# A change to a kernel

A Trainium2 kernel in raw Bass. Each change is traced through the code before it is run; then its result is given, and at the end why.

## The inputs

From the reference program:

~~~python
kernel_name = 'mk_lm_tower_d1_tok_ids1024_r4_3a3f6a'
~~~

The reference program's inputs, by name, type and shape:

~~~text
x: int32 [4, 512]
L0_tok_W: float32 [50257, 256]
L0_attn_Wq: float32 [256, 256]
L0_attn_bq: float32 [256]
L0_attn_Wk: float32 [256, 256]
L0_attn_bk: float32 [256]
L0_attn_Wv: float32 [256, 256]
L0_attn_bv: float32 [256]
L0_attn_Wo: float32 [256, 256]
L0_attn_bo: float32 [256]
L0_ffn_W_qkv: float32 [256, 768]
L0_ffn_b_qkv: float32 [768]
L0_ffn_W_gate: float32 [256, 8]
L0_ffn_b_gate: float32 [8]
L0_ffn_W_experts: float32 [8, 256, 256]
L0_ffn_b_experts: float32 [8, 256]
~~~

## The kernel

This version passes the check below. Parts that the changes do not touch are left out, as marked.

~~~python
from contextlib import ExitStack
import numpy as np
import concourse.bass as bass
from concourse import mybir
F32 = mybir.dt.float32
BF16 = mybir.dt.bfloat16
I32 = mybir.dt.int32
U32 = mybir.dt.uint32
ALU = mybir.AluOpType
ACT = mybir.ActivationFunctionType
AX = mybir.AxisListType
P = 128
B = 4
T = 512
NT = T // P
D = 256
NC = D // P
H = 16
HD = D // H
G = 4
GH = H // G
E = 8
TOP_K = 2
PARTS = 3
Q_PART = [0, 0, 1, 1, 0, 2]
K_PART = [0, 1, 0, 1, 2, 0]
NB = len(Q_PART)
SHIFT_ROW = NB * HD
# ... lines 29 to 35 stand in the diff
TWO_ONES = float(np.array([0x3F803F80], np.uint32).view(np.float32)[0])
# ... lines 37 to 52 stand in the diff
        def sb(name, shape, dt=F32):
            return ctx.enter_context(nc.sbuf_tensor(name, shape, dt))
        def sem(name):
            return ctx.enter_context(nc.semaphore(name))
# ... lines 57 to 60 left out
        h2 = sb("h2", [P, NT, D])
        y = h2
        xn = [sb(f"xn{k}", [P, NT, D]) for k in (0, 1)]
        xT = [sb(f"xT{k}", [P, NC, T]) for k in (0, 1)]
        w_q = sb("w_q", [P, NC, D])
        w_k = sb("w_k", [P, NC, D])
        w_v = sb("w_v", [P, NC, D])
        w_o = sb("w_o", [P, NC, D])
        w_qkv = sb("w_qkv", [P, NC, 3 * D])
        w_gate = sb("w_gate", [P, NC, E])
        w_exp = sb("w_exp", [P, NC, E, D])
        qk_bias = [sb(f"qk_bias{k}", [P, 2, NC]) for k in (0, 1)]
        v_bias = [sb(f"v_bias{k}", [P, D]) for k in (0, 1)]
        o_bias = sb("o_bias", [P, D])
        gate_bias = sb("gate_bias", [P, E])
        exp_bias = sb("exp_bias", [E, D])
        parts = [sb(f"parts{k}", [P, 4, PARTS, T], BF16) for k in (0, 1)]
        rest = [sb(f"rest{k}", [P, 2, T]) for k in (0, 1)]
        QS = [sb(f"QS{k}", [P, H, T], BF16) for k in (0, 1)]
        KS = [sb(f"KS{k}", [P, H, T], BF16) for k in (0, 1)]
        VS = [sb(f"VS{k}", [P, NT, H, VW]) for k in (0, 1)]
        prob = sb("prob", [P, 2, GH, T])
        OT = sb("OT", [P, T])
        AO = xn[FULL]
        AOT = xT[FULL]
# ... lines 86 to 90 left out
        ident = sb("ident", [P, P])
# ... lines 92 to 94 left out
        stats = sb("stats", [P, NT, 6])
# ... lines 96 to 109 left out
        combT = prob[0:E, 1, 0, :]
        before = sb("before", [P, E, E])
        rank = sb("rank", [P, NT, E])
        comb = sb("comb", [P, NT, E])
        SC = [ctx.enter_context(nc.psum_tensor(f"SC{i}", [P, T], F32)) for i in (0, 1)]
        ST = ctx.enter_context(nc.psum_tensor("ST", [P, 4, T], F32))
        OB = ctx.enter_context(nc.psum_tensor("OB", [P, T], F32))
# ... lines 117 to 122 stand in the diff
        s_gather = sem("other_rows_gathered")
        s_w = sem("qkv_weights_loaded")
        s_w2 = sem("other_weights_loaded")
        s_const = sem("constants_set")
        s_zero = sem("zeros_set")
        s_ones = sem("ones_set")
        s_stats = both("stats")
# ... lines 130 to 133 left out
        s_xn = both("xn")
        s_xT_ps = both("xT_in_psum")
        s_xT = both("xT")
        s_qk_ps = both("qk_in_psum")
        s_part1 = both("part1")
        s_rest = both("rest")
        s_part2 = both("part2")
        s_part3 = both("part3")
        s_v_ps = both("v_in_psum")
        s_v = both("v")
# ... lines 144 to 150 left out
        s_shT = both("shiftT")
# ... lines 152 to 158 left out
        s_norm = both("group_normalised")
        s_hb = sem("bo_added")
        s_ao_ps = sem("AO_turned")
        s_ao = sem("AOT")
        s_wo_ps = sem("projected")
        s_h2 = sem("h2")
        s_gate_ps = sem("gate_in_psum")
        s_gs = sem("gate_steps")
        s_gexp = sem("gate_exp")
        s_comb = sem("comb")
        s_comb_ps = sem("comb_turned")
        s_combT = sem("combT")
        s_eb_ps = sem("expert_bias_in_psum")
        s_y0 = sem("y_begun")
        s_moe_ps = sem("expert_in_psum")
        s_moe = sem("expert_added")
        s_yadd = sem("attention_added")
        s_out = sem("output_written")
        GATE_STEPS = 9
# ... lines 178 to 241 left out
        def _(pool):
# ... lines 243 to 265 left out
            pool.affine_select(out=before[:, :, :], in_=before[:, :, :], compare_op=ALU.is_gt, fill=0.0,
                               base=0, pattern=[[1, E], [-1, E]], channel_multiplier=0).then_inc(s_const, 1)
# ... lines 268 to 274 left out
            def third_part(kind, b, i):
                pool.wait_ge(s_part2[kind], at(b, 4, i + 1))
                pool.tensor_tensor(parts[kind][:, i, 2, :], rest[kind][:, i % 2, :], parts[kind][:, i, 1, :],
                                   ALU.subtract).then_inc(s_part3[kind], 1)
            def add_bo(b):
                pool.wait_ge(s_xn[LOCAL], at(b, NT, NT))
                for t in range(NT):
                    pool.tensor_tensor(h[:, b * NT + t, :], h[:, b * NT + t, :], o_bias[:, :], ALU.add)\
                        .then_inc(s_hb, 1)
# ... lines 284 to 292 stand in the diff
                    add_bo(b + 1)
                for g in range(G):
                    pool.wait_ge(s_norm[FULL], at(b, G, g + 1))
                    pool.wait_ge(s_moe, at(b, NT * E, NT * E))
                    part = y[:, :, g * GH * HD:(g + 1) * GH * HD]
                    pool.tensor_tensor(part, part, AF[:, :, :], ALU.add).then_inc(s_yadd, 1)
# ... lines 299 to 304 left out
            add_bo(0)
            with pool.Fori(0, B - 1) as b:
                row(b, True)
# ... lines 308 to 326 stand in the diff
                    act.wait_ge(s_shrow[kind], at(b, 32 * G, 32 * g))
                act.copy(shiftT[kind][:, :], X_bf[0:2 * GH, 0:T]).then_inc(s_shT[kind], 1)
            def copy_OT(kind, b, g):
                act.wait_ge(s_pv[kind], at(b, UNITS, NT * (g + 1)))
                if g > 0:
                    act.wait_ge(s_OT_ps[kind], at(b, G, g))
                elif kind == FULL:
                    act.wait_ge(s_OT_ps[LOCAL], at(b, G, G))
                act.copy(OT[:, :], OB[:, :]).then_inc(s_OT[kind], 1)
            def exps(kind, b, u):
# ... lines 337 to 341 left out
                for e in range(EXPS[kind]):
                    n = EXPS[kind] * u + e
                    act.wait_ge(s_st_ps[kind], at(b, EXPS[kind] * UNITS, n + 1))
                    if kind == FULL:
                        dst, src = prob[:, slot, 2 * e:2 * e + 2, :], ST[:, 2 * e:2 * e + 2, :]
                    else:
                        w = 2 * P if u % NT < NT - 1 else P
                        dst, src = prob[:, slot, :, 0:w], ST_local[:, 4 * slot:4 * slot + 4, 0:w]
                    act.activation(dst, src, ACT.Exp, scale=SCALE).then_inc(s_prob[kind], 1)
# ... lines 351 to 386 stand in the diff
                row(b, True)
# ... lines 388 to 397 stand in the diff
                dve.tensor_tensor(mean[kind][:, :], mean_e, mean_o, ALU.add).then_inc(s_join[kind], 1)
                dve.tensor_tensor(var[kind][:, :], sq_e, sq_o, ALU.add).then_inc(s_join[kind], 1)
                dve.wait_ge(s_join[kind], at(b, 4, 3))
                dve.scalar_tensor_tensor(out=apart[:, :], in0=apart[:, :], scalar=0.25, in1=apart[:, :],
                                         op0=ALU.mult, op1=ALU.mult).then_inc(s_join[kind], 1)
                dve.tensor_scalar(mean[kind][:, :], mean[kind][:, :], 0.5, None, ALU.mult).then_inc(s_mv[kind], 1)
                dve.wait_ge(s_join[kind], at(b, 4, 4))
                dve.scalar_tensor_tensor(out=var[kind][:, :], in0=var[kind][:, :], scalar=1.0 / D, in1=apart[:, :],
                                         op0=ALU.mult, op1=ALU.add).then_inc(s_mv[kind], 1)
            def norm_apply(kind, b):
                dve.wait_ge(s_rstd[kind], at(b, 1, 1))
                for t in range(NT):
# ... lines 410 to 432 stand in the diff
                dve.wait_ge(s_sc_ps[kind], at(b, n * H, k + 1))
                if kind == FULL:
                    dve.tensor_reduce(neg_max[FULL][:, i, head:head + 1], SC[k % 2][:, :], AX.X, ALU.max,
                                      negate=True).then_inc(s_max[kind], 1)
                else:
                    dve.tensor_reduce(neg_max[LOCAL][:, 2 * i:2 * i + 2, head],
                                      SC[k % 2][:, :].rearrange("p (w k) -> p w k", w=2), AX.X, ALU.max,
                                      negate=True).then_inc(s_max[kind], 1)
                if (k + 1) % (n * GH) == 0:
                    g = head // GH
                    own = neg_max[kind][:, :, g * GH:(g + 1) * GH]
                    dve.wait_ge(s_max[kind], at(b, n * H, k + 1))
                    if g > 0:
                        dve.wait_ge(s_shT_ps[kind], at(b, G, g))
                    dve.tensor_copy(shift[kind][:, :, 0:GH], own).then_inc(s_sh1[kind], 1)
                    dve.wait_ge(s_sh1[kind], at(b, G, g + 1))
                    dve.tensor_tensor(shift[kind][:, :, GH:2 * GH], own, shift[kind][:, :, 0:GH], ALU.subtract)\
                        .then_inc(s_sh[kind], 1)
            def normalise(kind, b, g):
                dve.wait_ge(s_OT_ps[kind], at(b, G, g + 1))
                o = X[:, :].rearrange("p (t i v) -> p t i v", t=NT, i=GH)
                dve.reciprocal(rden[:, :, :], o[:, :, :, HD]).then_inc(s_rden[kind], 1)
                dve.wait_ge(s_rden[kind], at(b, G, g + 1))
                if kind == FULL and g > 0:
                    dve.wait_ge(s_yadd, at(b, G, g))
                dst = AF[:, :, :] if kind == FULL else AO[:, :, g * GH * HD:(g + 1) * GH * HD]
                for t in range(NT):
                    last = dve.tensor_tensor(dst[:, t, :].rearrange("p (i d) -> p i d", i=GH), o[:, t, :, 0:HD],
                                             rden[:, t, :].unsqueeze(2).to_broadcast([P, GH, HD]), ALU.mult)
# ... lines 462 to 486 stand in the diff
                by_e = gexp[:, :, :].unsqueeze(3).to_broadcast([P, NT, E, E])
                by_j = gexp[:, :, :].unsqueeze(2).to_broadcast([P, NT, E, E])
                dve.tensor_tensor(above[:, :, :, :], by_j, by_e, ALU.is_gt)
                step(dve.tensor_tensor(equal[:, :, :, :], by_j, by_e, ALU.is_equal), 5)
                step(dve.tensor_tensor(equal[:, :, :, :], equal[:, :, :, :],
                                       before[:, :, :].unsqueeze(1).to_broadcast([P, NT, E, E]), ALU.mult), 6)
                step(dve.tensor_tensor(above[:, :, :, :], above[:, :, :, :], equal[:, :, :, :], ALU.add), 7)
                step(dve.tensor_reduce(rank[:, :, :], above[:, :, :, :], AX.X, ALU.add), 8)
                step(dve.scalar_tensor_tensor(out=rank[:, :, :], in0=rank[:, :, :], scalar=TOP_K - 0.5,
# ... lines 496 to 518 stand in the diff
                    leave_rest(LOCAL, b + 1, 0)
                    leave_rest(LOCAL, b + 1, 1)
                dve.wait_ge(s_hb, at(b, NT, NT))
                dve.wait_ge(s_out, at(b, 16, 1))
# ... lines 523 to 562 stand in the diff
            with dve.Fori(0, B - 1) as b:
                row(b, True)
            row(B - 1, False)
# ... lines 566 to 598 stand in the diff
                if k >= 2:
# ... lines 600 to 606 stand in the diff
                bank = SC[k % 2]
                if kind == FULL:
                    pe.matmul(bank[:, :], QS[FULL][0:SHIFT_ROW, head, i * P:(i + 1) * P], KS[FULL][0:SHIFT_ROW, head, :],
                              start=True, stop=True).then_inc(s_sc_ps[FULL], 1)
                    return
                for w in (2 * i, 2 * i + 1):
# ... lines 613 to 623 left out
                    mm = pe.matmul(bank[:, o + P:o + 2 * P], ident_bf[:, :], mask_q[:, :], start=False,
                                   stop=(w % 2 == 1), skip_group_check=True)
                mm.then_inc(s_sc_ps[LOCAL], 1)
            def turn_shift(kind, b, g):
                pe.wait_ge(s_sh[kind], at(b, G, g + 1))
                for t in range(NT):
                    mm = pe.transpose(X_bf[0:2 * GH, t * P:(t + 1) * P], shift[kind][:, t, :], ident_bf[:, :])
                mm.then_inc(s_shT_ps[kind], 1)
            def scores(kind, b, u, e):
# ... lines 633 to 636 left out
                if kind == FULL:
# ... lines 638 to 641 left out
                    for i in (2 * e, 2 * e + 1):
                        head = g * GH + i
                        mm = pe.matmul(ST[:, i, :], KS[FULL][0:KROWS, head, keys], QS[FULL][0:KROWS, head, :],
# ... lines 645 to 650 left out
                for i in range(GH):
                    head = g * GH + i
                    bank = ST_local[:, 4 * (u % 2) + i, :]
                    pe.matmul(bank[:, 0:w], KS[LOCAL][0:KROWS, head, keys], QS[LOCAL][0:KROWS, head, kt * P:kt * P + w],
                              start=(i % 2 == 0), stop=False, skip_group_check=True)
                    mm = pe.matmul(bank[:, 0:P], ident_bf[:, :], mask_k[:, :], start=False, stop=(i % 2 == 1),
                                   skip_group_check=True)
                mm.then_inc(s_st_ps[LOCAL], 1)
            def times_v(kind, b, u, half=0):
# ... lines 660 to 663 left out
                if kt == 0:
                    if g > 0:
                        pe.wait_ge(s_OT[kind], at(b, G, g))
                    elif kind == FULL:
                        pe.wait_ge(s_y0, at(b, 2, 1))
# ... lines 669 to 671 left out
                for i in range(GH):
                    mm = pe.matmul(OB[VW * i:VW * (i + 1), columns], VS[kind][:, kt, g * GH + i, :],
                                   prob[:, u % 2, i, source], start=(kt == 0 and half == 0),
                                   stop=(kt == NT - 1), skip_group_check=True)
                if kind == LOCAL or half == 1:
                    mm.then_inc(s_pv[kind], 1)
            def turn_O(kind, b, g):
                pe.wait_ge(s_OT[kind], at(b, G, g + 1))
                for t in range(NT):
                    mm = pe.transpose(X[:, t * P:(t + 1) * P], OT[:, t * P:(t + 1) * P], ident[:, :])
                mm.then_inc(s_OT_ps[kind], 1)
            def slots(kind, b, more):
# ... lines 684 to 707 stand in the diff
                        row_scores(*step)
                    if u > 0 and kind == FULL:
# ... lines 710 to 808 stand in the diff
_INS = ['x', 'L0_tok_W', 'L0_attn_Wq', 'L0_attn_bq', 'L0_attn_Wk', 'L0_attn_bk', 'L0_attn_Wv', 'L0_attn_bv',
        'L0_attn_Wo', 'L0_attn_bo', 'L0_ffn_W_qkv', 'L0_ffn_b_qkv', 'L0_ffn_W_gate', 'L0_ffn_b_gate',
        'L0_ffn_W_experts', 'L0_ffn_b_experts']
# ... lines 812 to 827 left out
~~~

## The check

Each version is built for the chip and then run in the instruction-level simulator with its race detector on. The run must end, and the outputs must be finite and agree with the reference within bounds. A version can fail by a data race, a semaphore race, a deadlock, NaN or inf, wrong values, a read of memory that it has not written, or a refusal by the build. The simulator fills memory that was never written with NaN and refuses most reads of bytes that still belong to an earlier tile.

## Change 1, to the kernel above

~~~diff
--- before.py
+++ after.py
@@ -29,7 +29,7 @@
 KROWS = SHIFT_ROW + 2
 VW = 32
 UNITS = G * NT
-LEAD = 7
+LEAD = (7, 6)
 EPS = 1e-5
 NEG = -1.0e38
 SCALE = float(HD) ** -0.5
@@ -37,16 +37,21 @@
 LOCAL, FULL = 0, 1
 SMAX_TILES = (2, 4)
 EXPS = (1, 2)
-BEHIND = [0] * NT + [2, 2, 3] * 4
+PAIRS = NT * E // 4
+BESIDE = [0, 0, 0, 0, 4, 6, 6, 6, 2]
+BIAS_PAIR = 2
+FIRST_SHIFT = 2
 def at(b, per_batch, k):
     return b * per_batch + k
-def qk_bank(kind, i):
-    return (i + 2) % 4 if kind == LOCAL else i
+def expert_bank(s):
+    return 2 * (s // E) + s % 2, s % E // 2, (s + 2) % 4
 def ahead_of(kind, b, u, more):
-    if u + LEAD < H:
-        return [(kind, b, SMAX_TILES[kind] * (u + LEAD) + i) for i in range(SMAX_TILES[kind])]
+    head = u + LEAD[kind]
+    if head < H:
+        return [(kind, b, SMAX_TILES[kind] * head + i) for i in range(SMAX_TILES[kind])]
     if kind == FULL and more:
-        return [(LOCAL, b + 1, SMAX_TILES[LOCAL] * (u + LEAD - H) + i) for i in range(SMAX_TILES[LOCAL])]
+        first, end = (-(-SMAX_TILES[LOCAL] * LEAD[LOCAL] * (head - H + j) // LEAD[FULL]) for j in (0, 1))
+        return [(LOCAL, b + 1, k) for k in range(first, end)]
     return []
 def tower(nc, x, tok_w, wq, bq, wk, bk, wv, bv, wo, bo, wqkv, bqkv, wg, bg, wexp, bexp, out):
     with ExitStack() as ctx:
@@ -117,6 +122,8 @@
         X = ctx.enter_context(nc.psum_tensor("X", [P, T], F32))
         X_bf = X[:, :].bitcast(BF16)
         ST_local = ST[:, :, :].rearrange("p a (i w) -> p (a i) w", i=2)
+        xT_bank = [[SC[0][:, :], SC[1][:, :]], [ST[:, 0, :], ST[:, 1, :]]]
+        qk_bank = [[SC[0][:, :], SC[1][:, :], ST[:, 2, :], ST[:, 3, :]], [ST[:, i, :] for i in (2, 3, 0, 1)]]
         scratch = [nc.dram_tensor(f"scratch{k}", [4, P, PARTS, T], BF16).ap() for k in (0, 1)]
         s_ids = sem("ids_loaded")
         s_first = sem("first_rows_gathered")
@@ -284,9 +291,12 @@
             def row(b, more):
                 if more:
                     inv_std(LOCAL, b + 1)
-                    for i in range(4):
+                    for i in (0, 1):
                         third_part(LOCAL, b + 1, i)
                 inv_std(FULL, b)
+                if more:
+                    for i in (2, 3):
+                        third_part(LOCAL, b + 1, i)
                 for i in range(4):
                     third_part(FULL, b, i)
                 if more:
@@ -308,19 +318,16 @@
             row(B - 1, False)
         @block.scalar
         def _(act):
-            def turn_x(kind, b):
-                for c in range(NC):
-                    act.wait_ge(s_xT_ps[kind], at(b, NC, c + 1))
-                    act.copy(xT[kind][:, c, :], (ST[:, c, :] if kind == LOCAL else SC[c][:, :]))\
-                        .then_inc(s_xT[kind], 1)
-            def two_parts(kind, b, m):
-                for i in (2 * m, 2 * m + 1):
-                    act.wait_ge(s_qk_ps[kind], at(b, 4, i + 1))
-                    act.activation(parts[kind][:, i, 0, :], ST[:, qk_bank(kind, i), :], ACT.Identity,
-                                   bias=qk_bias[kind][:, i % 2, m:m + 1]).then_inc(s_part1[kind], 1)
-                for i in (2 * m, 2 * m + 1):
-                    act.wait_ge(s_rest[kind], at(b, 4, i + 1))
-                    act.copy(parts[kind][:, i, 1, :], rest[kind][:, i % 2, :]).then_inc(s_part2[kind], 1)
+            def first_part(kind, b, i):
+                act.wait_ge(s_qk_ps[kind], at(b, 4, i + 1))
+                act.activation(parts[kind][:, i, 0, :], qk_bank[kind][i], ACT.Identity,
+                               bias=qk_bias[kind][:, i % 2, i // 2:i // 2 + 1]).then_inc(s_part1[kind], 1)
+            def second_part(kind, b, i):
+                act.wait_ge(s_rest[kind], at(b, 4, i + 1))
+                act.copy(parts[kind][:, i, 1, :], rest[kind][:, i % 2, :]).then_inc(s_part2[kind], 1)
+            def copy_AO(b, c):
+                act.wait_ge(s_ao_ps, at(b, NC, c + 1))
+                act.copy(AOT[:, c, :], ST[:, c, :]).then_inc(s_ao, 1)
             def copy_shift(kind, b, g):
                 act.wait_ge(s_shT_ps[kind], at(b, G, g + 1))
                 if g > 0:
@@ -351,36 +358,48 @@
             def slots(kind, b, more):
                 for u in range(UNITS):
                     exps(kind, b, u)
-                    if u % 4 == 1 and u < 12:
+                    if u % 4 == 1 + kind and u < 12:
                         copy_shift(kind, b, u // 4 + 1)
-                    if u == 13 and kind == FULL and more:
+                    if u == 14 and kind == FULL and more:
                         copy_shift(LOCAL, b + 1, 0)
                     if u % 4 == 0 and u > 0:
                         copy_OT(kind, b, u // 4 - 1)
                 copy_OT(kind, b, G - 1)
             def row(b, more):
                 slots(LOCAL, b, more)
-                if more:
-                    turn_x(LOCAL, b + 1)
-                    two_parts(LOCAL, b + 1, 0)
+                copy_AO(b, 0)
+                if more:
+                    first_part(LOCAL, b + 1, 0)
+                    first_part(LOCAL, b + 1, 1)
+                copy_AO(b, 1)
+                if more:
+                    second_part(LOCAL, b + 1, 0)
+                    second_part(LOCAL, b + 1, 1)
+                    first_part(LOCAL, b + 1, 2)
+                    first_part(LOCAL, b + 1, 3)
                 for c in range(NC):
-                    act.wait_ge(s_ao_ps, at(b, NC, c + 1))
-                    act.copy(AOT[:, c, :], SC[c][:, :]).then_inc(s_ao, 1)
-                if more:
-                    two_parts(LOCAL, b + 1, 1)
-                turn_x(FULL, b)
-                for m in range(NC):
-                    two_parts(FULL, b, m)
+                    act.wait_ge(s_xT_ps[FULL], at(b, NC, c + 1))
+                    act.copy(xT[FULL][:, c, :], xT_bank[FULL][c]).then_inc(s_xT[FULL], 1)
+                if more:
+                    second_part(LOCAL, b + 1, 2)
+                    second_part(LOCAL, b + 1, 3)
                 act.wait_ge(s_gs, at(b, GATE_STEPS, 3))
                 act.activation(gexp[:, :, :], logit[:, :, :], ACT.Exp).then_inc(s_gexp, 1)
+                for m in range(NC):
+                    first_part(FULL, b, 2 * m)
+                    first_part(FULL, b, 2 * m + 1)
+                    second_part(FULL, b, 2 * m)
+                    second_part(FULL, b, 2 * m + 1)
                 act.wait_ge(s_comb_ps, at(b, 1, 1))
                 act.copy(combT[:, :], X[0:E, :]).then_inc(s_combT, 1)
                 copy_shift(FULL, b, 0)
                 slots(FULL, b, more)
             act.wait_ge(s_w, 16 * QK_LOADS)
-            turn_x(LOCAL, 0)
             for m in range(NC):
-                two_parts(LOCAL, 0, m)
+                first_part(LOCAL, 0, 2 * m)
+                first_part(LOCAL, 0, 2 * m + 1)
+                second_part(LOCAL, 0, 2 * m)
+                second_part(LOCAL, 0, 2 * m + 1)
             copy_shift(LOCAL, 0, 0)
             act.wait_ge(s_w2, 16 * OTHER_LOADS)
             with act.Fori(0, B - 1) as b:
@@ -388,10 +407,10 @@
             row(B - 1, False)
         @block.vector
         def _(dve):
-            def norm_stats(kind, b):
-                for t in range(NT):
-                    src = h[:, b * NT + t, :] if kind == LOCAL else h2[:, t, :]
-                    dve.bn_stats(stats[:, t, :], src).then_inc(s_stats[kind], 1)
+            def row_stats(kind, b, t):
+                src = h[:, b * NT + t, :] if kind == LOCAL else h2[:, t, :]
+                dve.bn_stats(stats[:, t, :], src).then_inc(s_stats[kind], 1)
+            def mean_var(kind, b):
                 dve.wait_ge(s_stats[kind], at(b, NT, NT))
                 mean_e, sq_e, mean_o, sq_o = (stats[:, :, j] for j in (1, 2, 4, 5))
                 dve.tensor_tensor(apart[:, :], mean_e, mean_o, ALU.subtract).then_inc(s_join[kind], 1)
@@ -410,23 +429,24 @@
                     src = h[:, b * NT + t, :] if kind == LOCAL else h2[:, t, :]
                     dve.tensor_scalar(xn[kind][:, t, :], src, mean[kind][:, t:t + 1], rstd[kind][:, t:t + 1],
                                       ALU.subtract, ALU.mult).then_inc(s_xn[kind], 1)
-            def leave_rest(kind, b, m):
-                for i in (2 * m, 2 * m + 1):
-                    dve.wait_ge(s_part1[kind], at(b, 4, i + 1))
-                    if m > 0:
-                        dve.wait_ge(s_part3[kind], at(b, 4, i - 1))
-                    dve.scalar_tensor_tensor(out=rest[kind][:, i % 2, :], in0=ST[:, qk_bank(kind, i), :],
-                                             scalar=qk_bias[kind][:, i % 2, m:m + 1],
-                                             in1=parts[kind][:, i, 0, :], op0=ALU.add, op1=ALU.subtract)\
-                        .then_inc(s_rest[kind], 1)
-            def store_v(kind, b):
-                for j in range(2):
-                    dve.wait_ge(s_v_ps[kind], at(b, 2, j + 1))
-                    src = ST[:, 2 + j, :] if kind == LOCAL else SC[j][:, :]
-                    dve.tensor_tensor(VS[kind][:, 2 * j:2 * j + 2, :, 0:HD],
-                                      src.rearrange("p (t n d) -> p t n d", t=2, n=H),
-                                      v_bias[kind][:, :].rearrange("p (o n d) -> p o n d", o=1, n=H)
-                                      .to_broadcast([P, 2, H, HD]), ALU.add).then_inc(s_v[kind], 1)
+            def copy_x(b):
+                for c in range(NC):
+                    dve.wait_ge(s_xT_ps[LOCAL], at(b, NC, c + 1))
+                    dve.tensor_copy(xT[LOCAL][:, c, :], xT_bank[LOCAL][c]).then_inc(s_xT[LOCAL], 1)
+            def leave_rest(kind, b, i):
+                dve.wait_ge(s_part1[kind], at(b, 4, i + 1))
+                if i >= 2:
+                    dve.wait_ge(s_part3[kind], at(b, 4, i - 1))
+                dve.scalar_tensor_tensor(out=rest[kind][:, i % 2, :], in0=qk_bank[kind][i],
+                                         scalar=qk_bias[kind][:, i % 2, i // 2:i // 2 + 1],
+                                         in1=parts[kind][:, i, 0, :], op0=ALU.add, op1=ALU.subtract)\
+                    .then_inc(s_rest[kind], 1)
+            def store_v(kind, b, j):
+                dve.wait_ge(s_v_ps[kind], at(b, 2, j + 1))
+                dve.tensor_tensor(VS[kind][:, 2 * j:2 * j + 2, :, 0:HD],
+                                  SC[j][:, :].rearrange("p (t n d) -> p t n d", t=2, n=H),
+                                  v_bias[kind][:, :].rearrange("p (o n d) -> p o n d", o=1, n=H)
+                                  .to_broadcast([P, 2, H, HD]), ALU.add).then_inc(s_v[kind], 1)
             def maxima(kind, b, k):
                 n = SMAX_TILES[kind]
                 head, i = k // n, k % n
@@ -462,25 +482,35 @@
                 last.then_inc(s_norm[kind], 1)
             def slots(kind, b, more):
                 for u in range(UNITS):
-                    if u % 4 == 2 and u >= 6:
-                        normalise(kind, b, u // 4 - 1)
+                    if u % 4 == 2 - 2 * kind and u >= 6:
+                        normalise(kind, b, u // 4 - 1 - kind)
                     for step in ahead_of(kind, b, u, more):
                         maxima(*step)
                     if kind == LOCAL and more and u == 9:
-                        norm_stats(LOCAL, b + 1)
-                    if kind == LOCAL and more and u == 12:
+                        for t in range(NT):
+                            row_stats(LOCAL, b + 1, t)
+                        mean_var(LOCAL, b + 1)
+                    if kind == LOCAL and more and u == 11:
                         norm_apply(LOCAL, b + 1)
-                normalise(kind, b, G - 1)
-            def gate(b):
+                    if kind == LOCAL and more and u == 13:
+                        copy_x(b + 1)
+                for g in range(G - 1 - kind, G):
+                    normalise(kind, b, g)
+            def gate_step(b, ins, k):
+                ins.then_inc(s_gs, 1)
+                dve.wait_ge(s_gs, at(b, GATE_STEPS, k))
+            def gate_logits(b):
                 def step(ins, k):
-                    ins.then_inc(s_gs, 1)
-                    dve.wait_ge(s_gs, at(b, GATE_STEPS, k))
+                    gate_step(b, ins, k)
                 dve.wait_ge(s_gate_ps, at(b, 1, 1))
                 step(dve.tensor_tensor(logit[:, :, :], X[:, 0:NT * E].rearrange("p (t e) -> p t e", t=NT),
                                        gate_bias[:, :].unsqueeze(1).to_broadcast([P, NT, E]), ALU.add), 1)
                 step(dve.tensor_reduce(neg_top[:, :], logit[:, :, :], AX.X, ALU.max, negate=True), 2)
                 step(dve.tensor_tensor(logit[:, :, :], logit[:, :, :],
                                        neg_top[:, :].unsqueeze(2).to_broadcast([P, NT, E]), ALU.add), 3)
+            def gate_weights(b):
+                def step(ins, k):
+                    gate_step(b, ins, k)
                 dve.wait_ge(s_gexp, at(b, 1, 1))
                 step(dve.tensor_reduce(gden[:, :], gexp[:, :, :], AX.X, ALU.add), 4)
                 dve.reciprocal(grec[:, :], gden[:, :])
@@ -496,23 +526,26 @@
                                               in1=gexp[:, :, :], op0=ALU.is_lt, op1=ALU.mult), 9)
                 dve.tensor_tensor(comb[:, :, :], rank[:, :, :],
                                   grec[:, :].unsqueeze(2).to_broadcast([P, NT, E]), ALU.mult).then_inc(s_comb, 1)
-            def begin_y(b):
+            def add_biases(b, n):
+                dve.wait_ge(s_moe, at(b, NT * E, n))
                 for j in range(2):
                     dve.wait_ge(s_eb_ps, at(b, 2, j + 1))
                     src = (OB, X)[j][:, :].rearrange("p (t n) -> p t n", t=2)
-                    dve.tensor_tensor(y[:, 2 * j:2 * j + 2, :], src, h2[:, 2 * j:2 * j + 2, :], ALU.add)\
+                    dve.tensor_tensor(y[:, 2 * j:2 * j + 2, :], src, y[:, 2 * j:2 * j + 2, :], ALU.add)\
                         .then_inc(s_y0, 1)
-            def add_experts(b, s):
-                t, j = s // 4, s % 4
-                dve.wait_ge(s_moe_ps, at(b, NT * E // 2, s + 1))
-                for e in (2 * j, 2 * j + 1):
-                    if e == 0:
-                        dve.wait_ge(s_y0, at(b, 2, 2))
-                    else:
-                        dve.wait_ge(s_moe, at(b, NT * E, t * E + e))
-                    dve.scalar_tensor_tensor(out=y[:, t, :], in0=ST[:, j, (e % 2) * D:(e % 2 + 1) * D],
-                                             scalar=comb[:, t, e:e + 1], in1=y[:, t, :],
-                                             op0=ALU.mult, op1=ALU.add).then_inc(s_moe, 1)
+            def add_expert(b, n):
+                s = 2 * (n // 4) + n % 2
+                t, j, bank = expert_bank(s)
+                e = 2 * j + n % 4 // 2
+                if n % 4 < 2:
+                    dve.wait_ge(s_moe_ps, at(b, NT * E // 2, s + 1))
+                if n == 4 * BIAS_PAIR:
+                    dve.wait_ge(s_y0, at(b, 2, 2))
+                elif n % (2 * E) >= 2:
+                    dve.wait_ge(s_moe, at(b, NT * E, n - 1))
+                dve.scalar_tensor_tensor(out=y[:, t, :], in0=ST[:, bank, (e % 2) * D:(e % 2 + 1) * D],
+                                         scalar=comb[:, t, e:e + 1], in1=y[:, t, :],
+                                         op0=ALU.mult, op1=ALU.add).then_inc(s_moe, 1)
             def row(b, more):
                 slots(LOCAL, b, more)
                 if more:
@@ -523,40 +556,61 @@
                 for j in range(2):
                     dve.wait_ge(s_wo_ps, at(b, 2, j + 1))
                     dve.tensor_tensor(h2[:, 2 * j:2 * j + 2, :],
-                                      SC[j][:, :].rearrange("p (t n) -> p t n", t=2),
+                                      ST[:, j, :].rearrange("p (t n) -> p t n", t=2),
                                       h[:, bass.ds(b * NT + 2 * j, 2), :], ALU.add).then_inc(s_h2, 1)
-                dve.wait_ge(s_h2, at(b, 2, 2))
-                norm_stats(FULL, b)
+                    dve.wait_ge(s_h2, at(b, 2, j + 1))
+                    row_stats(FULL, b, 2 * j)
+                    row_stats(FULL, b, 2 * j + 1)
+                mean_var(FULL, b)
+                if more:
+                    store_v(LOCAL, b + 1, 0)
                 norm_apply(FULL, b)
                 if more:
-                    store_v(LOCAL, b + 1)
-                leave_rest(FULL, b, 0)
-                leave_rest(FULL, b, 1)
-                store_v(FULL, b)
-                gate(b)
-                begin_y(b)
+                    leave_rest(LOCAL, b + 1, 2)
+                    leave_rest(LOCAL, b + 1, 3)
+                    store_v(LOCAL, b + 1, 1)
+                gate_logits(b)
+                for i in range(4):
+                    leave_rest(FULL, b, i)
+                gate_weights(b)
+                for j in range(2):
+                    store_v(FULL, b, j)
                 k = 0
-                for n, behind in enumerate(BEHIND):
-                    add_experts(b, n)
-                    for _ in range(behind):
-                        maxima(FULL, b, k)
-                        k += 1
+                for q in range(PAIRS + 1):
+                    if q == BIAS_PAIR + 1:
+                        add_biases(b, 4 * (q - 1))
+                    adds = range(4 * (q - 1), 4 * q) if q > 0 else range(0)
+                    for i in range(max(len(adds), BESIDE[q])):
+                        if q == PAIRS and i < len(adds):
+                            add_expert(b, adds[i])
+                        if i < BESIDE[q] and q < PAIRS:
+                            maxima(FULL, b, k)
+                            k += 1
+                        if q < PAIRS and i < len(adds):
+                            add_expert(b, adds[i])
+                for i in range(BESIDE[PAIRS]):
+                    maxima(FULL, b, k)
+                    k += 1
                 slots(FULL, b, more)
             def set_ones(k):
                 dve.memset(KS[k][SHIFT_ROW:KROWS, :, :].bitcast(F32), TWO_ONES).then_inc(s_ones, 1)
                 dve.memset(VS[k][:, :, :, HD + 1:VW], 0.0).then_inc(s_ones, 1)
                 dve.memset(VS[k][:, :, :, HD:HD + 1], 1.0).then_inc(s_ones, 1)
             dve.memset(apart[:, :], 0.0).then_inc(s_out, 1)
+            set_ones(LOCAL)
             dve.wait_ge(s_first, 16 * NT)
-            norm_stats(LOCAL, 0)
+            for t in range(NT):
+                row_stats(LOCAL, 0, t)
+            mean_var(LOCAL, 0)
             norm_apply(LOCAL, 0)
-            set_ones(LOCAL)
+            copy_x(0)
             dve.wait_ge(s_w, 16 * QK_LOADS)
-            leave_rest(LOCAL, 0, 0)
-            leave_rest(LOCAL, 0, 1)
-            store_v(LOCAL, 0)
+            for i in range(4):
+                leave_rest(LOCAL, 0, i)
+            for j in range(2):
+                store_v(LOCAL, 0, j)
             set_ones(FULL)
-            for k in range(LEAD * SMAX_TILES[LOCAL]):
+            for k in range(LEAD[LOCAL] * SMAX_TILES[LOCAL]):
                 maxima(LOCAL, 0, k)
             dve.wait_ge(s_gather, 16 * NT * (B - 1))
             dve.wait_ge(s_w2, 16 * OTHER_LOADS)
@@ -566,33 +620,30 @@
         @block.tensor
         def _(pe):
             def turn_x(kind, b):
-                pe.wait_ge(s_xn[kind], at(b, NT, NT))
+                for t in range(NT):
+                    pe.wait_ge(s_xn[kind], at(b, NT, t + 1))
+                    for c in range(NC):
+                        mm = pe.transpose(xT_bank[kind][c][:, t * P:(t + 1) * P], xn[kind][:, t, c * P:(c + 1) * P],
+                                          ident[:, :])
+                        if t == NT - 1:
+                            mm.then_inc(s_xT_ps[kind], 1)
+            def project_qk(kind, b, i):
+                pe.wait_ge(s_xT[kind], at(b, NC, NC))
+                j, m = i % 2, i // 2
                 for c in range(NC):
-                    bank = ST[:, c, :] if kind == LOCAL else SC[c][:, :]
-                    for t in range(NT):
-                        mm = pe.transpose(bank[:, t * P:(t + 1) * P], xn[kind][:, t, c * P:(c + 1) * P], ident[:, :])
-                    mm.then_inc(s_xT_ps[kind], 1)
-            def project_qk(kind, b, m):
-                pe.wait_ge(s_xT[kind], at(b, NC, NC))
-                for j in range(2):
-                    i = 2 * m + j
+                    w = (w_q, w_k)[j][:, c, m * P:(m + 1) * P] if kind == LOCAL else \
+                        w_qkv[:, c, j * D + m * P:j * D + (m + 1) * P]
+                    mm = pe.matmul(qk_bank[kind][i], w, xT[kind][:, c, :], start=(c == 0), stop=(c == NC - 1))
+                mm.then_inc(s_qk_ps[kind], 1)
+            def project_v(kind, b, j):
+                if kind == LOCAL:
+                    pe.wait_ge(s_rest[LOCAL], at(b, 4, j + 1))
+                for t in (2 * j, 2 * j + 1):
                     for c in range(NC):
-                        w = (w_q, w_k)[j][:, c, m * P:(m + 1) * P] if kind == LOCAL else \
-                            w_qkv[:, c, j * D + m * P:j * D + (m + 1) * P]
-                        mm = pe.matmul(ST[:, qk_bank(kind, i), :], w, xT[kind][:, c, :],
+                        w = w_v[:, c, :] if kind == LOCAL else w_qkv[:, c, 2 * D:3 * D]
+                        mm = pe.matmul(SC[j][:, (t % 2) * D:(t % 2 + 1) * D], xT[kind][:, c, t * P:(t + 1) * P], w,
                                        start=(c == 0), stop=(c == NC - 1))
-                    mm.then_inc(s_qk_ps[kind], 1)
-            def project_v(kind, b):
-                for j in range(2):
-                    if kind == LOCAL:
-                        pe.wait_ge(s_rest[LOCAL], at(b, 4, j + 1))
-                    bank = ST[:, 2 + j, :] if kind == LOCAL else SC[j][:, :]
-                    for t in (2 * j, 2 * j + 1):
-                        for c in range(NC):
-                            w = w_v[:, c, :] if kind == LOCAL else w_qkv[:, c, 2 * D:3 * D]
-                            mm = pe.matmul(bank[:, (t % 2) * D:(t % 2 + 1) * D], xT[kind][:, c, t * P:(t + 1) * P], w,
-                                           start=(c == 0), stop=(c == NC - 1))
-                    mm.then_inc(s_v_ps[kind], 1)
+                mm.then_inc(s_v_ps[kind], 1)
             def row_scores(kind, b, k):
                 n = SMAX_TILES[kind]
                 head, i = k // n, k % n
@@ -600,7 +651,9 @@
                     pe.wait_ge(s_max[kind], at(b, n * H, k - 1))
                 elif kind == FULL:
                     pe.wait_ge(s_v[FULL], at(b, 2, 2))
-                elif not isinstance(b, int) or b > 0:
+                elif isinstance(b, int) and b == 0:
+                    pe.wait_ge(s_v[LOCAL], 2)
+                else:
                     pe.wait_ge(s_max[FULL], at(b - 1, 4 * H, 4 * H))
                 if head % 8 == 0 and i == 0:
                     pe.wait_ge(s_stacked[head // 8][kind], at(b, 16 * 2 * NB, 16 * 2 * NB))
@@ -684,24 +737,28 @@
                 for u in range(UNITS):
                     ahead = ahead_of(kind, b, u, more)
                     quarters = [ahead[i * len(ahead) // 4:(i + 1) * len(ahead) // 4] for i in range(4)]
-                    scores(kind, b, u, 0)
                     if kind == FULL:
+                        scores(kind, b, u, 0)
                         for step in quarters[0]:
                             row_scores(*step)
                         scores(kind, b, u, 1)
                         for step in quarters[1]:
                             row_scores(*step)
                     else:
+                        if u > 0:
+                            scores(kind, b, u, 0)
                         for step in quarters[0] + quarters[1]:
                             row_scores(*step)
-                    if u % 4 == 1 and u < 12:
+                    if u % 4 == 1 + kind and u < 12:
                         pe.wait_ge(s_shT[kind], at(b, G, u // 4 + 1))
-                        if u == 9:
+                        if u // 4 == 2:
                             pe.wait_ge(s_norm[kind], at(b, G, 1))
                         turn_shift(kind, b, u // 4 + 1)
-                    if u == 13 and kind == FULL and more:
+                    if u == 14 and kind == FULL and more:
                         pe.wait_ge(s_norm[FULL], at(b, G, 2))
                         turn_shift(LOCAL, b + 1, 0)
+                    if u == 15 and kind == FULL:
+                        turn_O_in(kind, b, u, more)
                     if u > 0:
                         times_v(kind, b, u - 1)
                     for step in quarters[2]:
@@ -710,99 +767,118 @@
                         times_v(kind, b, u - 1, 1)
                     for step in quarters[3]:
                         row_scores(*step)
-                    if u % 4 == 1 and u >= 5:
-                        if u < 12:
-                            pe.wait_ge(s_shT[kind], at(b, G, u // 4 + 2))
-                        else:
-                            pe.wait_ge(s_norm[kind], at(b, G, 2))
-                        if u == 13 and kind == FULL and more:
-                            pe.wait_ge(s_shT[LOCAL], at(b + 1, G, 1))
-                        turn_O(kind, b, u // 4 - 1)
+                    if u % 4 == 1 + 2 * kind and u >= 5 and u < 15:
+                        turn_O_in(kind, b, u, more)
+                    if kind == LOCAL and more and u == 12:
+                        turn_x(LOCAL, b + 1)
+                    if kind == LOCAL and more and u == 14:
+                        project_qk(LOCAL, b + 1, 0)
                 for half in range(1 + kind):
                     times_v(kind, b, UNITS - 1, half)
+            def turn_O_in(kind, b, u, more):
+                if u < 12:
+                    pe.wait_ge(s_shT[kind], at(b, G, u // 4 + 2))
+                elif kind == FULL and more:
+                    pe.wait_ge(s_shT[LOCAL], at(b + 1, G, 1))
+                else:
+                    pe.wait_ge(s_norm[kind], at(b, G, 2))
+                turn_O(kind, b, u // 4 - 1)
             def last_group(kind, b):
                 pe.wait_ge(s_norm[kind], at(b, G, G - 1))
                 turn_O(kind, b, G - 1)
-            def two_experts(b, s):
-                t, j = s // 4, s % 4
-                if t == 0:
-                    pe.wait_ge(s_rest[FULL], at(b, 4, j + 1))
-                else:
-                    pe.wait_ge(s_moe, at(b, NT * E, (t - 1) * E + 2 * j + 2))
-                for c in range(NC):
-                    mm = pe.matmul(ST[:, j, :], xT[FULL][:, c, t * P:(t + 1) * P], w_exp[:, c, 2 * j:2 * j + 2, :],
-                                   start=(c == 0), stop=(c == NC - 1))
-                mm.then_inc(s_moe_ps, 1)
+            def turn_AO(b, c):
+                pe.wait_ge(s_norm[LOCAL], at(b, G, 2 * (c + 1)))
+                for t in range(NT):
+                    mm = pe.transpose(ST[:, c, t * P:(t + 1) * P], AO[:, t, c * P:(c + 1) * P], ident[:, :])
+                mm.then_inc(s_ao_ps, 1)
+            def two_experts(b, s, c):
+                t, j, bank = expert_bank(s)
+                if c == 0 and s < 4:
+                    pe.wait_ge(s_rest[FULL], at(b, 4, s + 1))
+                elif c == 0:
+                    pe.wait_ge(s_moe, at(b, NT * E, 4 * (s // 2 - 2) + 3 + s % 2))
+                mm = pe.matmul(ST[:, bank, :], xT[FULL][:, c, t * P:(t + 1) * P], w_exp[:, c, 2 * j:2 * j + 2, :],
+                               start=(c == 0), stop=(c == NC - 1))
+                if c == NC - 1:
+                    mm.then_inc(s_moe_ps, 1)
             def row(b, more):
                 slots(LOCAL, b, more)
-                if more:
-                    turn_x(LOCAL, b + 1)
+                turn_AO(b, 0)
                 last_group(LOCAL, b)
                 if more:
-                    project_qk(LOCAL, b + 1, 0)
-                pe.wait_ge(s_norm[LOCAL], at(b, G, G))
-                for c in range(NC):
-                    for t in range(NT):
-                        mm = pe.transpose(SC[c][:, t * P:(t + 1) * P], AO[:, t, c * P:(c + 1) * P], ident[:, :])
-                    mm.then_inc(s_ao_ps, 1)
-                if more:
                     project_qk(LOCAL, b + 1, 1)
+                turn_AO(b, 1)
+                if more:
+                    project_qk(LOCAL, b + 1, 2)
                 pe.wait_ge(s_ao, at(b, NC, NC))
                 for j in range(2):
                     for t in (2 * j, 2 * j + 1):
                         for c in range(NC):
-                            mm = pe.matmul(SC[j][:, (t % 2) * D:(t % 2 + 1) * D], AOT[:, c, t * P:(t + 1) * P],
+                            mm = pe.matmul(ST[:, j, (t % 2) * D:(t % 2 + 1) * D], AOT[:, c, t * P:(t + 1) * P],
                                            w_o[:, c, :], start=(c == 0), stop=(c == NC - 1))
                     mm.then_inc(s_wo_ps, 1)
                 if more:
-                    project_v(LOCAL, b + 1)
+                    project_v(LOCAL, b + 1, 0)
+                    project_qk(LOCAL, b + 1, 3)
                 turn_x(FULL, b)
                 if more:
-                    pe.wait_ge(s_rest[LOCAL], at(b + 1, 4, 4))
-                    pe.wait_ge(s_v[LOCAL], at(b + 1, 2, 2))
-                for m in range(NC):
-                    project_qk(FULL, b, m)
-                project_v(FULL, b)
+                    project_v(LOCAL, b + 1, 1)
+                pe.wait_ge(s_xT[FULL], at(b, NC, NC))
                 for t in range(NT):
                     for c in range(NC):
                         mm = pe.matmul(X[:, t * E:(t + 1) * E], xT[FULL][:, c, t * P:(t + 1) * P], w_gate[:, c, :],
                                        start=(c == 0), stop=(c == NC - 1))
                 mm.then_inc(s_gate_ps, 1)
-                for n in range(4):
-                    two_experts(b, n)
-                pe.wait_ge(s_comb, at(b, 1, 1))
-                for t in range(NT):
-                    mm = pe.transpose(X[0:E, t * P:(t + 1) * P], comb[:, t, :], ident[:, :])
-                mm.then_inc(s_comb_ps, 1)
-                pe.wait_ge(s_combT, at(b, 1, 1))
+                if more:
+                    pe.wait_ge(s_rest[LOCAL], at(b + 1, 4, 4))
+                for i in range(4):
+                    project_qk(FULL, b, i)
+                if more:
+                    pe.wait_ge(s_v[LOCAL], at(b + 1, 2, 2))
                 for j in range(2):
-                    for t in (2 * j, 2 * j + 1):
-                        mm = pe.matmul((OB, X)[j][:, (t % 2) * D:(t % 2 + 1) * D], combT[:, t * P:(t + 1) * P],
-                                       exp_bias[:, :], start=True, stop=True)
-                    mm.then_inc(s_eb_ps, 1)
+                    project_v(FULL, b, j)
                 k = 0
-                for n in range(4, 4 * NT):
-                    two_experts(b, n)
-                    for _ in range(BEHIND[n]):
-                        row_scores(FULL, b, k)
-                        k += 1
-                pe.wait_ge(s_y0, at(b, 2, 2))
-                turn_shift(FULL, b, 0)
+                for q in range(PAIRS + 1):
+                    for i in range(4):
+                        if q < PAIRS:
+                            two_experts(b, 2 * q + i // 2, i % 2)
+                        for _ in range(BESIDE[q] * i // 4, BESIDE[q] * (i + 1) // 4):
+                            row_scores(FULL, b, k)
+                            k += 1
+                            if k == GH * SMAX_TILES[FULL] + FIRST_SHIFT:
+                                pe.wait_ge(s_y0, at(b, 2, 2))
+                                turn_shift(FULL, b, 0)
+                    if q == BIAS_PAIR - 1:
+                        pe.wait_ge(s_comb, at(b, 1, 1))
+                        for t in range(NT):
+                            mm = pe.transpose(X[0:E, t * P:(t + 1) * P], comb[:, t, :], ident[:, :])
+                        mm.then_inc(s_comb_ps, 1)
+                    if q == BIAS_PAIR:
+                        pe.wait_ge(s_combT, at(b, 1, 1))
+                        for j in range(2):
+                            for t in (2 * j, 2 * j + 1):
+                                mm = pe.matmul((OB, X)[j][:, (t % 2) * D:(t % 2 + 1) * D],
+                                               combT[:, t * P:(t + 1) * P], exp_bias[:, :], start=True, stop=True)
+                            mm.then_inc(s_eb_ps, 1)
                 slots(FULL, b, more)
+                if more:
+                    scores(LOCAL, b + 1, 0, 0)
                 last_group(FULL, b)
             pe.wait_ge(s_const, 5)
             pe.wait_ge(s_w, 16 * QK_LOADS)
             turn_x(LOCAL, 0)
-            project_qk(LOCAL, 0, 0)
-            project_qk(LOCAL, 0, 1)
-            project_v(LOCAL, 0)
-            for k in range(LEAD * SMAX_TILES[LOCAL]):
+            for i in range(4):
+                project_qk(LOCAL, 0, i)
+            for j in range(2):
+                project_v(LOCAL, 0, j)
+            for k in range(LEAD[LOCAL] * SMAX_TILES[LOCAL]):
                 row_scores(LOCAL, 0, k)
-            turn_shift(LOCAL, 0, 0)
+                if k + 1 == GH * SMAX_TILES[LOCAL] + FIRST_SHIFT:
+                    turn_shift(LOCAL, 0, 0)
             pe.wait_ge(s_rest[LOCAL], 4)
-            pe.wait_ge(s_v[LOCAL], 2)
             pe.wait_ge(s_ones, 6)
             pe.wait_ge(s_w2, 16 * OTHER_LOADS)
+            scores(LOCAL, 0, 0, 0)
             with pe.Fori(0, B - 1) as b:
                 row(b, True)
             row(B - 1, False)
~~~

### Trace

1. The diff in order.
- Constants: LEAD becomes (7, 6). PAIRS, BESIDE, BIAS_PAIR, `expert_bank` and a new `ahead_of` appear.
- Banks: LOCAL x transposes, q0/k0 and v use SC; FULL x transposes and the output projection use ST[0..1].
- Pool: LOCAL third parts are split around `inv_std(FULL)`.
- ACT: part copies are split per i, `copy_AO` reads ST, the gate Exp moves earlier, and `copy_shift` moves for FULL.
- DVE: `row_stats`/`mean_var`, `copy_x`, per-index `leave_rest`/`store_v`, a split gate, `add_biases` and `add_expert` replace the older pieces; `normalise` is later for FULL.
- PE: `turn_x` and `project_qk` enter the LOCAL slots, experts run in pairs with row maxima beside them, and `scores(LOCAL, b+1, 0, 0)` runs early.

2. Counts of maxima. BESIDE sums to 4+6+6+6+2 = 24 = 6*4, the FULL lead. For the LOCAL lead, FULL u=10..15 gives bounds ceil(14j/6) = 0,3,5,7,10,12,14, which makes 14 = 7*2. PE and DVE share these lists. `k == 18` first occurs beside q=6, after maxima 15 can raise `s_sh`, and waits `s_y0` 2, which DVE raises at q=3. No cycle appears there.

3. SC in the LOCAL slots. Does `turn_x(LOCAL, b+1)` at u=12 overwrite scores still being read? The last LOCAL maximum is k=31 at u=8, and `dve.wait_ge(s_max[kind], at(b, n * H, k + 1))` holds DVE there. `s_xn` comes later on DVE, at u=11, and PE waits on it. Then `project_qk(..., 0)` at u=14 waits `s_xT` = 2, so `copy_x` has read both banks. `project_v` j waits `s_rest` j+1, which follows ACT's read of the same bank through `s_part1`. SC closes.

4. ST around AO. LOCAL u=14 uses banks 0,1 and u=15 uses 2,3. `times_v` needs the probabilities (its wait lines are left out), so PE reaches `turn_AO` after them. The projection writes ST[0..1] after `s_ao` 2. FULL `turn_x` overwrites these after `s_xn[FULL]`, which DVE raises after reading both for h2. FULL q/k use ST[2], ST[3], ST[0], ST[1]; the first two wait `s_rest[LOCAL]` 4 and the last two follow `s_xT[FULL]` 2. The order holds.

5. Could the interleaving deadlock? DVE `leave_rest(LOCAL, b+1, 2)` needs part1 = 3 and part3 = 1. ACT issues first_part 2 before it waits for FULL x, and Pool does third parts 0,1 before `inv_std(FULL)`. Pool's parts 2,3 need ACT's second parts, after FULL x has been turned, which DVE has already supplied. ACT's Exp needs gate step 3; DVE reaches it without FULL parts. All these waits have earlier producers.

6. X and OB in the FULL slots. Shifts are turned at u=2,6,10 and O groups at u=7,11,15; DVE normalises groups 0,1 at u=8,12 and 2,3 at the end. At u=10 PE waits `s_norm` 1, at u=11 `s_shT` 4, at u=14 `s_norm` 2, and at u=15 the LOCAL shift copy made by ACT at its u=14. ACT's `copy_OT` for group 2 at u=12 needs `s_OT_ps` 2, given at PE's u=11. The chain advances. The early `scores(LOCAL, b+1, 0, 0)` follows FULL `times_v(15)`, and its shift wait lies in left-out lines.

7. Expert banks. s=0,1,2,3 give (t,j,bank) = (0,0,2), (1,0,3), (0,1,0), (1,1,1). `s_rest[FULL]` s+1 matches the bank that each rest read. s=4 waits `s_moe` 3 (the last use of s=0 is n=2) and s=5 waits 4; s=15 waits 4*5+4 = 24, and s=11's last use is n=23. The banks are safe.

8. y on DVE. n=2 waits `s_moe` 1, covering n=0 on the same t. `add_biases` waits 8, n=8 waits `s_y0` 2, and n=16,17 begin t=2,3 after the biases. Since `y = h2`, n=0 reads h2 as the base; the `s_h2` wait before `row_stats` covers that write. y closes.

9. Is `comb`, the other operand of `add_expert`, ordered too? It is written by `dve.tensor_tensor(comb[:, :, :], ...).then_inc(s_comb, 1)`, with no DVE wait behind it. Formerly `add_experts` at e=0 waited `s_y0` 2; `begin_y` waited `s_eb_ps`, and PE raised that after `s_combT`, hence after `s_comb`. The comb write was thereby covered.

10. Now n=0 runs at q=1. `n == 4 * BIAS_PAIR` is false (8), and `n % (2 * E) >= 2` is false, so its sole wait is `dve.wait_ge(s_moe_ps, at(b, NT * E // 2, s + 1))`, value 1 for row 0. PE raises that from `two_experts(b, 0, 1)`, whose waits are `s_rest[FULL]` 1 and, earlier, `s_xT` and `s_v[LOCAL]`. All these come from DVE work before `gate_weights`. PE's `s_comb` wait stands at the end of q=1, after s=0..3 have been issued. n=1 waits `s_moe_ps` 2, with the same history.

11. Can another instruction supply the missing edge? After comb, DVE runs `store_v(FULL, b, 0)` and `store_v(FULL, b, 1)`, which wait `s_v_ps`. PE's `project_v(FULL)` does not wait on `s_comb`, and nothing on DVE waits `s_v[FULL]`; PE's first wait on it is at row_scores k=0, beside q=4. BESIDE[0..3] is 0, so no maxima come between. Thus no semaphore path leads from the comb write to n=0's read of `comb[:, t, e:e + 1]`.

12. Does DVE queue order suffice? The Trainium skill's VectorE page says that the DRAIN does not make a same-engine read-after-write safe, with a per-partition scalar as its example; it also measured that one intervening DVE op removed the staleness. Two `store_v` instructions stand between, so the value is probably right, but that observation is not a semaphore. The kernel elsewhere waits on DVE for such dependencies, among them the `s_gs` steps, `s_rden`, `s_sh1`, `s_join`, `s_h2`. A detector that needs an ordering edge finds none here.

13. The gap occurs in every row, at n=0 and n=1, starting with b=0. Other moved accesses have closing waits, apart from the left-out lines. The forecast is a data race on `comb` between the gate's final write and the first expert addition. The remaining doubt is whether the detector accepts the intervening same-engine instructions as order; if so, no other fault is evident.

Verdict before the run: it fails with a data race (chance of passing: 27 in 100).

### Result

The version failed with a data race.

~~~text
RaceCondition: Single-core race (core 0)
READ(comb) without proper synchronization with prior op WRITE(comb) which is DVE instruction #143, but this READ is only synchronized with DVE instructions through #142.
Prior Instruction I-1506 : DVE TensorTensor wait:S[gate_steps]>=R[DVE_tmp_1503] out=[dt.float32@comb_set:[[32, 128], [1, 32]]] in=[dt.float32@rank_set:[[32, 128], [1, 32]], dt.float32@grec_set:[[4, 128], [1, 4], [0, 8]]] op=AluOpType.mult  update:S[comb]++1
Current Instruction I-1512 : DVE TensorScalarPtr wait:S[expert_in_psum]>=R[DVE_tmp_1399] out=[dt.float32@h2_set:[[1024, 128], [1, 256]]] in=[dt.float32@ST_set+1024:[[2048, 128], [1, 256]], dt.float32@comb_set:[[32, 128], [1, 1]], dt.float32@h2_set:[[1024, 128], [1, 256]]] op0=AluOpType.mult reverse0=False op1=AluOpType.add reverse1=False apply_transpose=False is_tensor_scalar_addr=False is_scalar_tensor_tensor=True is_tensor_tensor_scan=False negate_second_output=False  update:S[expert_added]++1
~~~

## Trying a fix

Steps 9 to 11 found this fault. DVE instruction #143 is the final `comb` write, `update:S[comb]++1`; #142 is only the bound that the `comb` read in I-1512 has reached. I-1512 waits on `expert_in_psum` alone. A DVE wait on `s_comb` before n=0 covers both n=0 and n=1.

~~~diff
--- before.py
+++ after.py
@@ -576,4 +576,5 @@
                 for j in range(2):
                     store_v(FULL, b, j)
+                dve.wait_ge(s_comb, at(b, 1, 1))
                 k = 0
                 for q in range(PAIRS + 1):
~~~

`s_comb` rises once per row, so `at(b, 1, 1)` counts exactly this row's write, already issued by DVE itself; the wait cannot deadlock and orders every later DVE read of `comb`. The next row's increment follows the wait on DVE. The early experts, the bias order and the bank waits stay. The remaining risk is a second fault that the first one hid, above all at the ST or shift waits in left-out lines. Chance of passing: 82 in 100.

The patched version passed the check.

The run confirms that one DVE wait on `s_comb`, placed after the two `store_v` calls, orders the `comb` write before n=0, n=1 and every later DVE read; the patched version was not run on a chip. The patch cures the fault and keeps the early experts. It gives up only DVE's freedom to start n=0 before the `comb` write completes, which the read needs. The left-out ST and shift waits that the forecast named raised no message.

## Why change 1 failed

The deciding rule: on the Trainium skill's VectorE page, the DRAIN does not make a same-engine read-after-write safe; for such a pair on DVE the detector accepts only a wait that covers the operand's writer, or an explicit drain between the two.

Before the change, `add_experts` at e=0 waited `s_y0`, which `begin_y` raised after `s_eb_ps`, and so after `s_combT`, `s_comb_ps` and `s_comb`. Moving the biases to pair 2 removed that path.

The page also measured that one intervening DVE op removes the staleness; two `store_v` instructions intervene here, so a chip would likely read right values (not run).

The trace in hindsight. Steps 9 to 11 decided it.

Step 2 is false in "first occurs beside q=6". BESIDE gives k = 4, 10 and 16 after q=4, 5 and 6, so k = 18 falls beside q=7. The `s_y0` wait is still met, since DVE runs `add_biases` at q=3.

Step 10 is false in "All these come from DVE work": `s_xT[FULL]` is raised by ACT's `act.copy(xT[FULL][:, c, :], ...)`. That copy does not depend on `s_comb`, so the finding stands.

Steps 4 and 6 rested on left-out waits in `times_v` and `scores`. The patched version keeps those lines and passes, which settles them for the simulator. Step 13's doubt is settled: the detector does not take the intervening instructions as order.

To carry over. When a change moves work ahead of a step whose semaphore chain indirectly covered a same-engine operand, list every operand of the moved instruction and find a wait that still covers its writer, including per-partition scalars such as `comb`.
